# A change to a kernel

A Trainium2 kernel in raw Bass. Each change is traced through the code before it is run; then its result is given, and at the end why.

## The inputs

The reference program's inputs, by name, type and shape:

~~~text
L0_attn_a_x: float32 [2, 1024, 128]
L0_attn_a_Wq: float32 [128, 128]
L0_attn_a_Wk: float32 [128, 128]
L0_attn_a_Wv: float32 [128, 128]
L0_attn_a_Wo: float32 [128, 128]
L0_attn_a_lq1: float32 [8]
L0_attn_a_lk1: float32 [8]
L0_attn_a_lq2: float32 [8]
L0_attn_a_lk2: float32 [8]
L0_attn_b_Wq: float32 [128, 128]
L0_attn_b_Wk: float32 [128, 128]
L0_attn_b_Wv: float32 [128, 128]
L0_attn_b_Wo: float32 [128, 128]
L0_attn_b_omega: float32 [128, 64]
L0_attn_b_W1: float32 [128, 512]
L0_attn_b_b1: float32 [512]
L0_attn_b_W2: float32 [512, 128]
L0_attn_b_b2: float32 [128]
L0_attn_b_gamma: float32 [128]
L0_attn_b_beta: float32 [128]
L0_ffn_router_w: float32 [128, 8]
L0_ffn_router_b: float32 [8]
L0_ffn_expert_w: float32 [8, 128, 128]
L0_ffn_expert_b: float32 [8, 128]
~~~

## The kernel

This version passes the check below. Parts that the changes do not touch are left out, as marked.

~~~python
import math
from contextlib import ExitStack
import concourse.bass as bass
from concourse import mybir
PACE = 19
MT_AT = 15
ST_AT = 9
EARLY = 0
CLEARED = 5
P = 128
B, S, D = 2, 1024, 128
TOK = B * S
NT = TOK // P
TB = S // P
GT = 4
NG = NT // GT
W5 = GT * P
HEADS = 8
HD = D // HEADS // 2
VD = 2 * HD
NU = B * HEADS
SLOTS = 3
TERMS = 6
KROWS = TERMS * HD
ZROWS = 96
MROW = 96
PARTS = 3
LAMBDA_INIT = 0.8 - 0.6 * math.exp(-0.3 * 6)
ATT_EPS = 1e-5
LN_EPS = 1e-5
SCORE_SCALE = HD ** -0.5
OPERAND_BOUND = 4.0e18
MASKED = -3.0e38
AG = 12
BC = 20
NE = 8
COPIES = 12
OHR = COPIES * NE
LH, LD, LM = 2, 64, 128
LU = B * LH
FEAT_EPS = 1e-6
LN2_EPS = 1e6
VW = 96
FF = 512
FC = FF // P
fp32 = mybir.dt.float32
bf16 = mybir.dt.bfloat16
ALU = mybir.AluOpType
ACT = mybir.ActivationFunctionType
AX = mybir.AxisListType
A_GROUPS = [(i, (h,)) for i in (7, 6, 5, 4) for h in (0, 1)] + [(i, (0, 1)) for i in (3, 2, 1, 0)]
B_CHUNKS = []
for half in (0, 1):
    for kt in range(8 if half == 0 else 4):
        width = min(512, 128 * ((8 if half == 0 else 4) - kt))
        for heads in (((0,), (1,)) if width > 256 else ((0, 1),)):
            B_CHUNKS.append((half, kt, heads, width))
assert len(A_GROUPS) == AG and len(B_CHUNKS) == BC
MASKS = [(half, kt) for half in (0, 1) for kt in ((4, 5, 6, 7) if half == 0 else (0, 1, 2, 3))]
def last_chunk(half, kt):
    return max(c for c, (hf, k, _, _) in enumerate(B_CHUNKS) if (hf, k) == (half, kt))
def hybrid_kernel(nc, x_d, wqT_d, wkT_d, wvT_d, woT_d, lam_d, bwq_d, bwk_d, bwv_d, bwo_d, omT_d,
                  w1_d, b1_d, w2_d, b2_d, gam_d, bet_d, rw_d, rb_d, ew_d, eb_d, out_d):
    ctx = ExitStack()
    with ctx:
        def sb(name, shape, dt=fp32):
            return ctx.enter_context(nc.sbuf_tensor(name, shape, dt))
        def sem(name):
            return ctx.enter_context(nc.semaphore(name))
        X = sb("X", [P, NT, D])
        arena = sb("arena", [P, NU * 2 * W5])
        E = sb("E", [P, 12, 2, W5])
# ... lines 73 to 76 left out
        NM = sb("NM", [P, SLOTS, 2, 2, 4])
        MR = sb("MR", [P, SLOTS, 2, 2, 4])
        M3 = sb("M3", [P, SLOTS, 2, 2, PARTS, 4], bf16)
        MT = sb("MT", [24, SLOTS, 2, P], bf16)
        ident = sb("ident", [P, P])
# ... lines 82 to 84 left out
        half_c = sb("half_c", [P, NT])
# ... lines 86 to 88 left out
        lams = sb("lams", [P, 4])
# ... lines 90 to 106 left out
        b1 = sb("b1", [P, FC])
        w2 = sb("w2", [P, FC, D])
        b2 = sb("b2", [P, 1])
        gam = sb("gam", [P, D])
        bet = sb("bet", [P, D])
        ps = ctx.enter_context(nc.psum_tensor("ps", [P, 8, W5], fp32))
        def view(big, at, shape):
            n = 1
            for k in shape:
                n *= k
            flat = big[:, at:at + n]
            if len(shape) == 1:
                return flat
            names = "abcd"[:len(shape)]
            return flat.rearrange("p (" + " ".join(names) + ") -> p " + " ".join(names),
                                  **{c: k for c, k in zip(names[1:], shape[1:])})
        Ef = E[:, :, :, :].rearrange("p a b c -> p (a b c)")
        XN = view(arena, 0, [NT, D])
        XT = view(arena, 2048, [TOK])
        QSb = [view(arena, 4096, [2, S]), view(arena, 14336, [2, S])]
        QR = view(arena, 6144, [2, S])
        QP = view(arena, 8192, [3072]).bitcast(bf16).rearrange("p (q t s) -> p q t s", q=2, t=3)
        QP2 = view(arena, 11264, [3072]).bitcast(bf16).rearrange("p (q t s) -> p q t s", q=2, t=3)
        QPb = [QP, QP2]
        OT = arena
        OA = view(Ef, 0, [B, TB * HEADS * 2, 17])
        RL = view(Ef, 4352, [B, TB * HEADS * 2])
        TT = view(Ef, 4608, [B, TB * HEADS * 2, VD])
        DD = view(Ef, 8704, [B, TB * HEADS, VD])
        SQ = view(Ef, 10752, [TB * HEADS, VD])
        MS = sb("MS", [P, B, TB * HEADS])
        OTT = view(arena, 0, [TOK])
        FXN = view(arena, 2048, [NT, D])
        FXT = view(arena, 4096, [TOK])
        XM = view(arena, 6144, [4, W5])
        YT = view(arena, 8192, [2, W5])
        LG = sb("LG", [P, NG, GT, NE])
        LE = sb("LE", [P, NG, GT, NE])
        MX = sb("MX", [P, 5, NG, GT])
        OH = sb("OH", [P, 2, GT, COPIES, NE], bf16)
        OHT = sb("OHT", [OHR, 2, W5], bf16)
        BX = view(arena, 0, [NT, D])
        BXT = view(arena, 2048, [TOK])
        QKT = view(arena, 4096, [2, TOK])
        EQK = view(arena, 8192, [2, NT, LH, LM])
        KP = view(Ef, 0, [NT, LH, LM])
        QKPT = view(Ef, 4096, [2, NT, LH, P])
        VA = sb("VA", [P, NT, LH, VW])
        Vuf = Vu[:, :, :, :].rearrange("p u a b -> p (u a b)")
        ST = view(Vuf, 0, [TB - 1, LU, VW])
        AM = view(Vuf, 2688, [2, LU, P])
        AO = view(arena, 2048, [NT, D])
        QKSQ = view(arena, 2048, [2, W5])
        NN = sb("NN", [P, 2, NT, LH])
        RM = sb("RM", [P, 2, NT, LH])
        DN = sb("DN", [P, 2, LU])
        AOT = view(arena, 8192, [TOK])
        H2 = view(arena, 10240, [NT, D])
        HT = view(arena, 12288, [TOK])
        HID = view(arena, 4096, [FC, W5])
        UT = view(arena, 14336, [2, W5])
        def hid(g):
            return view(arena, 4096 + 2048 * (g % 2), [FC, W5])
        q_scr = nc.dram_tensor("q_scratch", [NU * 2 * KROWS, S], bf16, kind="Internal").ap()
        k_scr = nc.dram_tensor("k_scratch", [NU * 2 * KROWS, S], bf16, kind="Internal").ap()
# ... lines 172 to 183 left out
        s_oz = sem("operands_cleared")
# ... lines 185 to 202 left out
        s_m = [[sem(f"maxima_placed_{s}_{h}") for h in range(2)] for s in range(SLOTS)]
# ... lines 204 to 207 left out
        s_mt = sem("maxima_transposed")
        s_mte = sem("maxima_in_sbuf")
        s_b = sem("score_chunk_ready")
        s_exp = sem("chunk_exponentiated")
        s_mask = sem("diagonal_masked")
        s_pv = sem("outputs_accumulated")
        s_pve = sem("outputs_stored")
        s_vs = sem("values_staged")
        s_lamr = sem("lambda_ready")
        block = ctx.enter_context(nc.Block())
        s_oT = sem("out_transposed")
        s_oA = sem("out_collected")
        s_ms = sem("head_squares_summed")
        s_hr = sem("head_rstd_ready")
        s_hd = sem("heads_joined")
        s_hs = sem("heads_squared")
        s_hn = sem("heads_normalised")
        s_oT2 = sem("heads_transposed")
        s_oT2e = sem("heads_transposed_in_sbuf")
# ... lines 227 to 237 left out
        def _(sp):
            xv = x_d.rearrange("(t p) d -> p t d", p=P)
            for g in range(NG):
                sp.dma_start(X[:, g * GT:(g + 1) * GT, :], xv[:, g * GT:(g + 1) * GT, :]).then_inc(s_x[g], 16)
                if g == 1:
                    for i, w in enumerate((wqT_d, wkT_d, wvT_d, woT_d)):
                        sp.dma_start(wT[:, i, :], w).then_inc(s_w, 16)
            sp.dma_start(lamv[:, :, :], lam_d.rearrange("(o a) d -> o a d", o=1).broadcast_to([P, 4, HD])).then_inc(s_lam, 16)
            for k, w in enumerate((bwq_d, bwk_d, bwv_d, bwo_d)):
                sp.dma_start(bw[:, k, :], w).then_inc(s_w2, 16)
# ... lines 248 to 256 left out
            def write_operands(b):
                rows = [scr.rearrange("(b r t) s -> b r t s", b=B, t=TERMS)[b] for scr in (q_scr, k_scr)]
                for part, terms in enumerate(((0, 1, 2), (3, 4), (5,))):
                    sp.wait_ge(s_cut, 10 * b + (2, 4, 5)[part])
                    for t in terms:
                        sp.dma_start(rows[1][:, t, :], QPb[b][:, 1, part, :]).then_inc(s_scr[b], 16)
                sp.wait_ge(s_cut, 10 * b + 10)
                for t0, n in ((0, 3), (3, 2), (5, 1)):
                    sp.dma_start(rows[0][:, t0:t0 + n, :], QPb[b][:, 0, 0:n, :]).then_inc(s_scr[b], 16)
            def load_operands(w, slot):
                for scr, op in ((q_scr, Qop), (k_scr, Kop)):
                    sp.dma_start(op[0:KROWS, slot, :, :],
                                 scr[bass.ds(w * (2 * KROWS), 2 * KROWS), :].rearrange("(h r) s -> r h s", h=2)
                                 ).then_inc(s_ld[slot], 16)
            def place_maxima(slot, half):
                q0 = (1 - half) * W5
                for h in range(2):
                    sp.dma_start(Qop[MROW:MROW + PARTS, slot, h, q0:q0 + W5].rearrange("r (t q) -> r t q", t=4),
                                 MT[12 * h:12 * h + 12, slot, half, :]).then_inc(s_m[slot][half], 16)
# ... lines 276 to 282 left out
            def unit(u, s, load=True, ahead=True):
                sp.wait_ge(s_b, u * BC + 1)
                if load:
                    load_operands(u + 2, (s + 2) % SLOTS)
                sp.wait_ge(s_mte, 2 * u + 2)
                place_maxima(s, 1)
                if ahead:
                    sp.wait_ge(s_mte, 2 * u + 3)
                    place_maxima((s + 1) % SLOTS, 0)
# ... lines 292 to 306 left out
        def _(pool):
            chain = [0]
            def link(ins):
                chain[0] += 1
                ins.then_inc(s_pool, 1)
                pool.wait_ge(s_pool, chain[0])
# ... lines 313 to 317 left out
            def rsqrt(out, var, tmp, eps, scale, done):
                link(pool.tensor_scalar(tmp, var, scale, eps, ALU.mult, ALU.add))
                pool.tensor_tensor(out, tmp, half_c[:, 0:1].broadcast_to(tmp.shape) if len(tmp.shape) > 1 else tmp,
                                   ALU.pow).then_inc(done, 1)
            pool.wait_ge(s_cst, 2)
            for g in range(NG):
# ... lines 324 to 326 left out
                if g == 1:
                    pool.memset(Qop[:, :, :, :].bitcast(fp32), 0.0).then_inc(s_oz, 1)
            link(pool.memset(Kop[:, :, :, :], 1.0))
            pool.memset(Kop[0:ZROWS, :, :, :].bitcast(fp32), 0.0).then_inc(s_oz, 1)
            link(pool.memset(maskT[:, :], 1.0))
            link(pool.affine_select(out=maskT[:, :], in_=maskT[:, :], compare_op=ALU.is_ge, fill=0.0, base=0,
                                    pattern=[[1, P]], channel_multiplier=-1))
            link(pool.memset(maskA[:, :], 0.0))
            pool.affine_select(out=maskA[:, :], in_=maskA[:, :], compare_op=ALU.is_ge, fill=MASKED, base=0,
                               pattern=[[-1, P]], channel_multiplier=1).then_inc(s_oz, 1)
            pool.tensor_copy(identb[:, :], ident[:, :]).then_inc(s_oz, 1)
            pool.memset(E[:, 8 + 1, :, 0:P], 0.0).then_inc(s_pv, 3)
            pool.memset(Vu[:, :, :, VD:32], 0.0).then_inc(s_vs, 1)
            pool.wait_ge(s_vs, 1)
            pool.memset(Vu[:, :, :, VD:VD + 1], 1.0).then_inc(s_oz, 1)
            def wait(sm, value):
                pool.wait_ge(sm, value)
                pool.sem_inc(s_pass, 1)
            def split(n, slot, half):
                src = NM[:, slot, half, :, :]
                part = [M3[:, slot, half, :, k, :] for k in range(PARTS)]
                rem = MR[:, slot, half, :, :]
                pool.tensor_copy(part[0], src).then_inc(s_sstep, 1)
                wait(s_sstep, n * 3 + 1)
                pool.tensor_tensor(rem, src, part[0], ALU.subtract).then_inc(s_sstep, 1)
                wait(s_sstep, n * 3 + 2)
                pool.tensor_copy(part[1], rem).then_inc(s_sstep, 1)
                wait(s_sstep, n * 3 + 3)
                pool.tensor_tensor(part[2], rem, part[1], ALU.subtract).then_inc(s_split, 1)
            def stage_values(u, slot):
                pool.tensor_copy(Vs[:, slot, :, :].rearrange("p a b -> p (a b)"),
                                 Vu[:, :, :, :].rearrange("p u a b -> p (u a b)")[:, bass.ds(u * (TB * 32), TB * 32)]
                                 ).then_inc(s_vs, 1)
            def mask(u, j):
                half, kt = MASKS[j]
                q0 = P * (kt % 4)
                wait(s_exp, u * BC + (2 + last_chunk(half, kt) + 1))
                diag = E[:, half * 8 + kt, :, q0:q0 + P]
                pool.affine_select(out=diag, in_=diag, compare_op=ALU.is_ge, fill=0.0, base=0,
                                   pattern=[[0, 2], [1, P]], channel_multiplier=-1).then_inc(s_mask, 1)
# ... lines 367 to 387 left out
            pool.wait_ge(s_ve, NG)
            pool.wait_ge(s_oz, CLEARED)
            stage_values(0, 0)
            wait(s_max, 8)
            split(0, 0, 0)
            wait(s_max, AG)
            split(1, 0, 1)
            def unit(u, s, ahead=True):
                if ahead:
                    wait(s_pv, 2 * u + 1)
                    stage_values(u + 1, (s + 1) % SLOTS)
                mask(u, 0)
                mask(u, 1)
                if ahead:
                    wait(s_max, u * AG + AG + 8)
                    split(2 * u + 2, (s + 1) % SLOTS, 0)
                for j in range(2, 8):
                    mask(u, j)
                if ahead:
                    wait(s_max, u * AG + 2 * AG)
                    split(2 * u + 3, (s + 1) % SLOTS, 1)
            with pool.Fori(0, 5) as t:
                for s in range(SLOTS):
                    unit(t * SLOTS + s, s)
            unit(NU - 1, (NU - 1) % SLOTS, ahead=False)
            for b in range(B):
                pool.wait_ge(s_ms, b + 1)
                rsqrt(MS[:, b, :], MS[:, b, :], MS[:, b, :], ATT_EPS, 1.0 / VD, s_hr)
            def ffn_rstd(f, g):
                r = slice(g * GT, (g + 1) * GT)
                pool.wait_ge(f["var"], g + 1)
                rsqrt(rstd[:, r], mv[:, r, 1], ve[:, r], LN_EPS, 1.0, f["rstd"])
# ... lines 420 to 428 left out
            for t in range(NT):
                pool.wait_ge(la["ex"], 4 * (t + 1))
                pool.tensor_scalar(KP[:, t, :, :].rearrange("p a b -> p (a b)"),
                                   EQK[:, 1, t, :, :].rearrange("p a b -> p (a b)"), c, FEAT_EPS,
                                   ALU.mult, ALU.add).then_inc(la["kp"], 1)
            for g in range(NG):
                r = slice(g * GT, (g + 1) * GT)
# ... lines 436 to 440 left out
        def _(act):
            for g in range(NG):
# ... lines 443 to 452 left out
                for g2 in (2 * b, 2 * b + 1):
                    act.wait_ge(s_vp, g2 + 1)
                    if g2 == 0:
                        act.wait_ge(s_oz, CLEARED)
                    src = ps[:, 6 + g2 % 2, :].rearrange("p (t h d) -> p h t d", t=GT, h=HEADS)
                    dst = Vu[:, b * HEADS:(b + 1) * HEADS, (g2 % 2) * GT:(g2 % 2 + 1) * GT, 0:VD]
# ... lines 459 to 461 left out
            act.wait_ge(s_lsum, 1)
            act.activation(lams[:, 2:4], lams[:, 0:2], ACT.Exp).then_inc(s_act, 1)
            def exp_chunk(u, c):
                half, kt, heads, width = B_CHUNKS[c]
                act.wait_ge(s_b, u * BC + (1 + c + 1))
                if c in (0, 14):
                    act.wait_ge(s_pv, 2 * u + (half + 2))
                bank = 4 + c % 2
                dst = E[:, half * 8 + kt, heads[0]:heads[-1] + 1, W5 - width:W5]
                src = ps[:, bank, 0:len(heads) * width].rearrange("p (h q) -> p h q", h=len(heads))
                act.activation(dst, src, ACT.Exp).then_inc(s_exp, 1)
            def store_outputs(u, half):
                act.wait_ge(s_pv, 2 * u + (half + 4))
                act.copy(OT[:, bass.ds(u * (2 * W5) + half * W5, W5)], ps[:, 6, :]).then_inc(s_pve, 1)
            act.wait_ge(s_oz, CLEARED)
            act.activation(warm[:, 0:1], half_c[:, 0:1], ACT.Exp).then_inc(s_exp, 2)
            def unit(u, ahead=True):
                for c in range(EARLY, BC):
                    exp_chunk(u, c)
                    if c == 18:
                        store_outputs(u, 0)
                if ahead:
                    for c in range(EARLY):
                        exp_chunk(u + 1, c)
                store_outputs(u, 1)
            for c in range(EARLY):
                exp_chunk(0, c)
            act.sem_inc(s_pve, 1)
            with act.Fori(0, 5) as t:
                for s in range(SLOTS):
                    unit(t * SLOTS + s)
            unit(NU - 1, ahead=False)
            for b in range(B):
                act.wait_ge(s_hd, b + 1)
                if b:
                    act.wait_ge(s_ms, b)
                act.activation(SQ[:, :, :], DD[:, b, :, :], ACT.Square).then_inc(s_hs, 1)
            for g in range(NG):
                act.wait_ge(s_oT2, g + 1)
                act.copy(OTT[:, g * W5:(g + 1) * W5], ps[:, g % 2, :]).then_inc(s_oT2e, 1)
            def ffn_act(f):
                def head(g):
                    act.wait_ge(f["xt"], g + 1)
                    act.copy(FXT[:, g * W5:(g + 1) * W5], ps[:, 0, :]).then_inc(f["xte"], 1)
                    act.wait_ge(f["sub"], g + 1)
                    act.activation(LE[:, g, :, :], LG[:, g, :, :], ACT.Exp).then_inc(f["exp"], 1)
                    act.wait_ge(f["oht"], g + 1)
                    if g >= 2:
                        act.wait_ge(f["y"], g - 1)
                    act.copy(OHT[:, g % 2, :], ps[0:OHR, 1, 0:W5 // 2].bitcast(bf16)).then_inc(f["ohte"], 1)
                head(0)
                for g in range(NG):
# ... lines 514 to 516 left out
                    if g >= 2:
                        act.wait_ge(f["yt"], g - 1)
                    act.copy(YT[:, g % 2, :], ps[:, 5 + g % 2, :]).then_inc(f["ye"], 1)
            ffn_act(ffn[0])
            for g in range(NG):
# ... lines 522 to 539 left out
            def store_features(t):
                act.wait_ge(la["ft"], t + 1)
                act.activation(QKPT[:, :, t, :, :], ps[:, 6 + t % 2, :].rearrange("p (q h s) -> p q h s", q=2, h=LH),
                               ACT.Copy, scale=c_feat, bias=FEAT_EPS).then_inc(la["fte"], 1)
# ... lines 544 to 574 left out
        def _(pe):
            def transposes(bank, srcs, idn, done):
                for k, src in enumerate(srcs):
                    last = pe.transpose(ps[:, bank, k * P:(k + 1) * P], src, idn)
                last.then_inc(done, 1)
            def feature_transposes(t):
                pe.wait_ge(la["ex"], 4 * (t + 1))
                if t >= 2:
                    pe.wait_ge(la["fte"], t - 1)
                if t < 2:
                    pe.wait_ge(la["sq"], 2 * NG)
                for k in range(4):
                    last = pe.transpose(ps[:, 6 + t % 2, k * P:(k + 1) * P], EQK[:, k // 2, t, k % 2, :], ident[:, :])
                last.then_inc(la["ft"], 1)
# ... lines 589 to 614 left out
            def score_group(w, n, slot):
                i, heads = A_GROUPS[n]
                kk = P * (i + 1)
                first = 2 * (n % 2)
                for j, h in enumerate(heads):
                    if len(heads) == 1:
                        pieces = [(first, 0, 0, min(kk, W5))] + ([(first + 1, 0, W5, kk)] if kk > W5 else [])
                    elif kk > 256:
                        pieces = [(first + j, 0, 0, kk)]
                    else:
                        pieces = [(first, j * kk, 0, kk)]
                    for bank, at, k0, k1 in pieces:
                        diag = k1 == kk
                        pe.matmul(ps[:, bank, at:at + k1 - k0], Qop[0:ZROWS, slot, h, i * P:(i + 1) * P],
                                  Kop[0:ZROWS, slot, h, k0:k1], start=True, stop=not diag)
                        if diag:
                            last = pe.matmul(ps[:, bank, at + k1 - k0 - P:at + k1 - k0], identb[:, :], maskA[:, :],
                                             start=False, stop=True)
                last.then_inc(s_a, 1)
            def score_chunk(u, c, slot):
                half, kt, heads, width = B_CHUNKS[c]
                q1 = S if half == 0 else W5
                pe.wait_ge(s_exp, u * BC + (c + 1))
                for j, h in enumerate(heads):
                    last = pe.matmul(ps[:, 4 + c % 2, j * width:(j + 1) * width],
                                     Kop[0:MROW + PARTS, slot, h, kt * P:(kt + 1) * P],
                                     Qop[0:MROW + PARTS, slot, h, q1 - width:q1], start=True, stop=True)
                last.then_inc(s_b, 1)
            def outputs(u, half, kt0, slot):
                last_kt = 7 if half == 0 else 3
                pe.wait_ge(s_exp, u * BC + (2 + last_chunk(half, kt0 + 1) + 1))
                masked = [j for j, (hf, kt) in enumerate(MASKS) if hf == half and kt <= kt0 + 1]
                if masked:
                    pe.wait_ge(s_mask, u * 8 + (max(masked) + 1))
                if kt0 == 0:
                    pe.wait_ge(s_pve, 2 * u + (half + 1))
                    if half == 0:
                        pe.wait_ge(s_vs, u + 2)
                for kt in (kt0, kt0 + 1):
                    q0 = 0 if (half == 0 and kt < 4) or (half == 1 and kt == 1) else P * (kt % 4)
                    for h in (0, 1):
                        col = 32 * (2 * h + kt % 2)
                        last = pe.matmul(ps[col:col + 32, 6, q0:W5], Vs[:, slot, kt, :],
                                         E[:, half * 8 + kt, h, q0:W5], start=kt < 2, stop=kt >= last_kt - 1)
                if kt0 + 1 == last_kt:
                    last.then_inc(s_pv, 1)
            def transpose_maxima(n, slot, half):
                pe.wait_ge(s_split, n + 1)
                pe.wait_ge(s_mte, n)
                pe.transpose(ps[0:24, 7, 0:P // 2].bitcast(bf16),
                             M3[:, slot, half, :, :, :].rearrange("p a b c -> p (a b c)"),
                             identb[:, :]).then_inc(s_mt, 1)
            pe.wait_ge(s_ld[0], 32)
            pe.wait_ge(s_oz, CLEARED)
            pe.wait_ge(s_qke, 4 * B)
            for n in range(AG):
                if n >= 2:
                    pe.wait_ge(s_max, n - 1)
                score_group(0, n, 0)
            transpose_maxima(0, 0, 0)
            def first_chunks(u, turn, slot):
                pe.wait_ge(s_m[slot][0], 32 * turn)
                for c in range(EARLY):
                    score_chunk(u, c, slot)
            pe.sem_inc(s_b, 1)
            def unit(u, t, s, ahead=True):
                nxt = (s + 1) % SLOTS
                loads = t + 1 if s < 2 else t + 2
                given = 0
                for c in range(BC):
                    if c == 14:
                        pe.wait_ge(s_m[s][1], 32 * (t + 1))
                    if c >= EARLY:
                        score_chunk(u, c, s)
                    if ahead and given < AG and c * AG >= given * PACE:
                        if given == 0:
                            pe.wait_ge(s_ld[nxt], 32 * loads)
                        pe.wait_ge(s_max, u * AG + (AG + given - 1))
                        score_group(u, given, nxt)
                        given += 1
                    if c == 3:
                        transpose_maxima(2 * u + 1, s, 1)
                    if c == MT_AT and ahead:
                        transpose_maxima(2 * u + 2, nxt, 0)
                    for at, half, kt0 in ((5, 0, 0), (9, 0, 2), (14, 0, 4), (16, 0, 6), (19, 1, 0)):
                        if c == at:
                            outputs(u, half, kt0, s)
                if ahead:
                    while given < AG:
                        pe.wait_ge(s_max, u * AG + (AG + given - 1))
                        score_group(u, given, nxt)
                        given += 1
                if ahead:
                    first_chunks(u + 1, loads, nxt)
                outputs(u, 1, 2, s)
            first_chunks(0, 1, 0)
            with pe.Fori(0, 5) as t:
                for s in range(SLOTS):
                    unit(t * SLOTS + s, t, s)
            unit(NU - 1, 5, 0, ahead=False)
            for n in range(2 * NU):
                if n == 0:
                    pe.wait_ge(s_pve, 2 * NU + 1)
                if n >= 8:
                    pe.wait_ge(s_oA, n - 7)
                transposes(n % 8, [OT[:, n * W5 + k * P:n * W5 + (k + 1) * P] for k in range(4)], ident[:, :], s_oT)
            for g in range(NG):
                if g == 0:
                    pe.wait_ge(s_oA, 2 * NU)
                pe.wait_ge(s_hn, g // 2 + 1)
                if g >= 2:
                    pe.wait_ge(s_oT2e, g - 1)
                b = g // 2
                dd = DD[:, b, :, :].rearrange("p (t h) d -> p t (h d)", t=TB)
                transposes(g % 2, [dd[:, (g % 2) * GT + k, :] for k in range(GT)], ident[:, :], s_oT2)
                pe.wait_ge(s_oT2e, g + 1)
                for k in range(GT):
                    t = g * GT + k
# ... lines 733 to 736 left out
                def head_x(g):
                    pe.wait_ge(f["xn"], g + 1)
                    if g:
                        pe.wait_ge(f["xte"], g)
                    transposes(0, [FXN[:, g * GT + k, :] for k in range(GT)], ident[:, :], f["xt"])
                def head_router(g):
                    pe.wait_ge(f["xte"], g + 1)
                    if g:
                        pe.wait_ge(f["sub"], g)
                    for k in range(GT):
                        t = g * GT + k
                        last = pe.matmul(ps[:, 2, k * OHR:(k + 1) * OHR], FXT[:, t * P:(t + 1) * P], rw[:, :],
                                         start=True, stop=True)
                    last.then_inc(f["lg"], 1)
                def head_onehot(g):
                    pe.wait_ge(f["oh"], g + 1)
                    if g:
                        pe.wait_ge(f["ohte"], g)
                    bank = ps[0:OHR, 1, 0:W5 // 2].bitcast(bf16)
                    for k in range(GT):
                        last = pe.transpose(bank[:, k * P:(k + 1) * P],
                                            OH[:, g % 2, k, :, :].rearrange("p a b -> p (a b)"), identb[:, :])
                    last.then_inc(f["oht"], 1)
                def spread(g, e):
                    n = g * NE + e
                    if n >= 2:
                        pe.wait_ge(f["xm"], n - 1)
                    pe.matmul(ps[:, 3 + n % 2, :], sel[:, e, :], OHT[:, g % 2, :], start=True, stop=True
                              ).then_inc(f["g"], 1)
                def expert(g, e):
                    pe.wait_ge(f["xm"], g * NE + e + 1)
                    mm = pe.matmul(ps[:, 5 + g % 2, :], ew[:, e, :], XM[:, e % 4, :], start=False, stop=e == NE - 1)
                    mm.then_inc(f["y"] if e == NE - 1 else f["e"], 1)
# ... lines 770 to 842 left out
            def at_products(c):
                if c >= 2:
                    pe.wait_ge(la["ate"], c - 1)
                for j in range(LU):
                    t, h = (j // LH) * TB + c, j % LH
                    last = pe.matmul(ps[:, c % 2, j * P:(j + 1) * P], QKPT[:, 1, t, h, :], QKPT[:, 0, t, h, :],
                                     start=True, stop=True)
                last.then_inc(la["at"], 1)
# ... lines 851 to 911 left out
        def _(dve):
            chain = [0]
            def fence(ins):
                chain[0] += 1
                ins.then_inc(s_dve, 1)
                dve.wait_ge(s_dve, chain[0])
            def stats(tiles, src, done):
                for t in tiles:
                    last = dve.bn_stats(st[:, t, :], src(t))
                fence(last)
                for t in tiles:
                    last = dve.bn_aggr(mv[:, t, :], st[:, t, :])
                last.then_inc(done, 1)
            def normalise(tiles, dst, src, done):
                for t in tiles:
                    last = dve.tensor_scalar(dst(t), src(t), mv[:, t, 0:1], rstd[:, t:t + 1], ALU.subtract, ALU.mult)
                last.then_inc(done, 1)
# ... lines 929 to 942 left out
            fence(last)
            dve.tensor_reduce(lams[:, 0:2], lamw[:, :, :], AX.X, ALU.add).then_inc(s_lsum, 1)
            def cut(b, qk, step):
                QS, part = QSb[b], QPb[b]
                dve.wait_ge(s_cut, 5 * (2 * b + 1 - qk) + step) if step else dve.wait_ge(s_qke, 4 * b + 2 * qk + 2)
                if step == 0:
                    last = dve.tensor_scalar(QS[:, qk, :], QS[:, qk, :], OPERAND_BOUND, -OPERAND_BOUND, ALU.min, ALU.max)
                elif step == 1:
                    last = dve.tensor_copy(part[:, qk, 0, :], QS[:, qk, :])
                elif step == 2:
                    last = dve.tensor_tensor(QR[:, qk, :], QS[:, qk, :], part[:, qk, 0, :], ALU.subtract)
                elif step == 3:
                    last = dve.tensor_copy(part[:, qk, 1, :], QR[:, qk, :])
                else:
                    last = dve.tensor_tensor(part[:, qk, 2, :], QR[:, qk, :], part[:, qk, 1, :], ALU.subtract)
                last.then_inc(s_cut, 1)
# ... lines 959 to 961 left out
            dve.wait_ge(s_act, 1)
            fence(dve.tensor_tensor(lams[:, 0:1], lams[:, 3:4], lams[:, 2:3], ALU.subtract))
            fence(dve.tensor_scalar(lams[:, 1:2], lams[:, 0:1], 1.0, -LAMBDA_INIT, ALU.mult, ALU.add))
            def maximum(w, n, slot):
                i, heads = A_GROUPS[n]
                kk = P * (i + 1)
                first = 2 * (n % 2)
                dve.wait_ge(s_a, w * AG + (n + 1))
                out = NM[:, slot, 0 if i >= 4 else 1, heads[0]:heads[-1] + 1, i % 4]
                if len(heads) == 1:
                    src = ps[:, first:first + 2, :].rearrange("p b c -> p (b c)")[:, 0:kk]
                elif kk > 256:
                    src = ps[:, first:first + 2, 0:kk]
                else:
                    src = ps[:, first, 0:2 * kk].rearrange("p (h k) -> p h k", h=2)
                dve.tensor_reduce(out, src, AX.X, ALU.max, negate=True).then_inc(s_max, 1)
            def store_maxima(n, slot, half):
                dve.wait_ge(s_mt, n + 1)
                dve.tensor_copy(MT[:, slot, half, :], ps[0:24, 7, 0:P // 2].bitcast(bf16)).then_inc(s_mte, 1)
            for n in range(AG):
                maximum(0, n, 0)
            store_maxima(0, 0, 0)
            def unit(u, s, ahead=True, cuts=()):
                nxt = (s + 1) % SLOTS
                cuts = list(cuts)
                for n in range(AG):
                    if ahead:
                        maximum(u + 1, n, nxt)
                    if n % 3 == 1 and cuts:
                        cut(1, *cuts.pop(0))
                    if n == 2:
                        store_maxima(2 * u + 1, s, 1)
                    if n == ST_AT and ahead:
                        store_maxima(2 * u + 2, nxt, 0)
            steps = [(qk, step) for qk in (1, 0) for step in range(5)]
            for u in range(SLOTS):
                unit(u, u, cuts=steps[4 * u:4 * u + 4])
            with dve.Fori(1, 5) as t:
                for s in range(SLOTS):
                    unit(t * SLOTS + s, s)
            unit(NU - 1, (NU - 1) % SLOTS, ahead=False)
            oa = OA[:, :, :, :].rearrange("p b (t u h) e -> p b t u h e", t=TB, u=HEADS)
            for n in range(2 * NU):
                u, half = n // 2, n % 2
                dve.wait_ge(s_oT, n + 1)
                t0 = 4 if half == 0 else 0
                src = ps[:, n % 8, :].rearrange("p (c h k e) -> p c h e k", c=4, h=2, k=2)[:, :, :, 0:17, :]
                dve.tensor_reduce(oa[:, u // HEADS, t0:t0 + 4, u % HEADS, :, :], src, AX.X, ALU.add
                                  ).then_inc(s_oA, 1)
            dve.wait_ge(s_oA, 2 * NU)
            for b in range(B):
                fence(dve.reciprocal(RL[:, b, :], OA[:, b, :, 16]))
                odd = RL[:, b, :].rearrange("p (n h) -> p n h", h=2)[:, :, 1]
                fence(dve.tensor_scalar(odd, odd, lams[:, 1:2], None, ALU.mult))
                fence(dve.tensor_tensor(TT[:, b, :, :], OA[:, b, :, 0:VD],
                                        RL[:, b, :].rearrange("p (n o) -> p n o", o=1).broadcast_to([P, TB * HEADS * 2, VD]),
                                        ALU.mult))
                tt = TT[:, b, :, :].rearrange("p (n h) d -> p n h d", h=2)
                dve.tensor_tensor(DD[:, b, :, :], tt[:, :, 0, :], tt[:, :, 1, :], ALU.add).then_inc(s_hd, 1)
            for b in range(B):
                dve.wait_ge(s_hs, b + 1)
                dve.tensor_reduce(MS[:, b, :], SQ[:, :, :], AX.X, ALU.add).then_inc(s_ms, 1)
            for b in range(B):
                dve.wait_ge(s_hd, b + 1)
                dve.wait_ge(s_hr, b + 1)
                fence(dve.tensor_scalar(RL[:, b, 0:TB * HEADS], MS[:, b, :], 1.0 - LAMBDA_INIT, None, ALU.mult))
                dve.tensor_tensor(DD[:, b, :, :], DD[:, b, :, :],
                                  RL[:, b, 0:TB * HEADS].rearrange("p (n o) -> p n o", o=1).broadcast_to([P, TB * HEADS, VD]),
                                  ALU.mult).then_inc(s_hn, 1)
            for g in range(NG):
                dve.wait_ge(s_wo, g + 1)
                xg = X[:, g * GT:(g + 1) * GT, :].rearrange("p a b -> p (a b)")
                dve.tensor_tensor(xg, ps[:, 2 + g, :], xg, ALU.add).then_inc(s_x1, 1)
            def ffn_dve(f, before):
                def head_steps(g):
                    tiles = range(g * GT, (g + 1) * GT)
                    def ln():
                        stats(tiles, lambda t: X[:, t, :], f["var"])
                    def norm():
                        dve.wait_ge(f["var"], g + 1)
                        dve.wait_ge(f["rstd"], g + 1)
                        normalise(tiles, lambda t: FXN[:, t, :], lambda t: X[:, t, :], f["xn"])
                    def b4(a):
                        return a.rearrange("p (t o) -> p t o", o=1).broadcast_to([P, GT, NE])
                    def logits():
                        dve.wait_ge(f["lg"], g + 1)
                        src = ps[:, 2, 0:GT * OHR].rearrange("p (t e) -> p t e", t=GT)[:, :, 0:NE]
                        fence(dve.tensor_tensor(LG[:, g, :, :], src,
                                                rb[:, :].rearrange("p (o e) -> p o e", o=1).broadcast_to([P, GT, NE]),
                                                ALU.add))
                        fence(dve.tensor_reduce(MX[:, 0, g, :], LG[:, g, :, :], AX.X, ALU.max))
                        dve.tensor_tensor(LG[:, g, :, :], LG[:, g, :, :], b4(MX[:, 0, g, :]), ALU.subtract
                                          ).then_inc(f["sub"], 1)
# ... lines 1055 to 1131 left out
            def causal(c):
                dve.wait_ge(la["at"], c + 1)
                if c >= 2:
                    dve.wait_ge(la["o"], c - 1)
                dve.tensor_tensor(AM[:, c % 2, :, :], ps[:, c % 2, :].rearrange("p (j q) -> p j q", j=LU), mt4,
                                  ALU.mult).then_inc(la["ate"], 1)
# ... lines 1138 to 1181 left out
def kernel(**inputs):
# ... lines 1183 to 1202 left out
    for name, arr in arrays:
        arr = _np.ascontiguousarray(arr)
        feed[name] = arr
        args.append(nc.dram_tensor(name, arr.shape, _mybir.dt.from_np(arr.dtype), kind="ExternalInput").ap())
    args.append(nc.dram_tensor("out", (TOK, D), _mybir.dt.float32, kind="ExternalOutput").ap())
# ... lines 1208 to 1211 left out
~~~

## The check

Each version is built for the chip and then run in the instruction-level simulator with its race detector on. The run must end, and the outputs must be finite and agree with the reference within bounds. A version can fail by a data race, a semaphore race, a deadlock, NaN or inf, wrong values, a read of memory that it has not written, or a refusal by the build. The simulator fills memory that was never written with NaN and refuses most reads of bytes that still belong to an earlier tile.

## Change 1, to the kernel above

~~~diff
--- before.py
+++ after.py
@@ -6,7 +6,7 @@
 MT_AT = 15
 ST_AT = 9
 EARLY = 0
-CLEARED = 5
+CLEARED = 6
 P = 128
 B, S, D = 2, 1024, 128
 TOK = B * S
@@ -27,6 +27,10 @@
 PARTS = 3
 LAMBDA_INIT = 0.8 - 0.6 * math.exp(-0.3 * 6)
 ATT_EPS = 1e-5
+HEAD_GAIN = 1.0 - LAMBDA_INIT
+HEADS_AT = 64
+HEADS_C = 1
+INVERT_AT = 1
 LN_EPS = 1e-5
 SCORE_SCALE = HD ** -0.5
 OPERAND_BOUND = 4.0e18
@@ -107,6 +111,7 @@
         b1 = sb("b1", [P, FC])
         w2 = sb("w2", [P, FC, D])
         b2 = sb("b2", [P, 1])
+        pick = sb("pick", [P, 2 * (VD + 1)])
         gam = sb("gam", [P, D])
         bet = sb("bet", [P, D])
         ps = ctx.enter_context(nc.psum_tensor("ps", [P, 8, W5], fp32))
@@ -128,14 +133,15 @@
         QP = view(arena, 8192, [3072]).bitcast(bf16).rearrange("p (q t s) -> p q t s", q=2, t=3)
         QP2 = view(arena, 11264, [3072]).bitcast(bf16).rearrange("p (q t s) -> p q t s", q=2, t=3)
         QPb = [QP, QP2]
-        OT = arena
-        OA = view(Ef, 0, [B, TB * HEADS * 2, 17])
-        RL = view(Ef, 4352, [B, TB * HEADS * 2])
-        TT = view(Ef, 4608, [B, TB * HEADS * 2, VD])
-        DD = view(Ef, 8704, [B, TB * HEADS, VD])
-        SQ = view(Ef, 10752, [TB * HEADS, VD])
-        MS = sb("MS", [P, B, TB * HEADS])
-        OTT = view(arena, 0, [TOK])
+        OT = view(arena, 2048, [2, W5])
+        TT = view(arena, 3072, [TB, 2, VD])
+        OD = view(arena, 3328, [TB, VD])
+        SQ = view(arena, 3456, [TB, VD])
+        RL = view(arena, 3584, [TB, 2])
+        MS = view(arena, 3600, [2, TB])
+        MV = view(arena, 3616, [TB])
+        DD = view(arena, 0, [TB, NU * VD])
+        OTT = view(arena, 14336, [TOK])
         FXN = view(arena, 2048, [NT, D])
         FXT = view(arena, 4096, [TOK])
         XM = view(arena, 6144, [4, W5])
@@ -215,12 +221,11 @@
         s_vs = sem("values_staged")
         s_lamr = sem("lambda_ready")
         block = ctx.enter_context(nc.Block())
-        s_oT = sem("out_transposed")
-        s_oA = sem("out_collected")
-        s_ms = sem("head_squares_summed")
-        s_hr = sem("head_rstd_ready")
-        s_hd = sem("heads_joined")
-        s_hs = sem("heads_squared")
+        s_hp = sem("heads_as_tokens")
+        s_hq = sem("head_sums_inverted")
+        s_ht = sem("heads_divided")
+        s_hs = sem("head_squares_summed")
+        s_hstep = sem("head_step")
         s_hn = sem("heads_normalised")
         s_oT2 = sem("heads_transposed")
         s_oT2e = sem("heads_transposed_in_sbuf")
@@ -339,6 +344,12 @@
             pool.memset(Vu[:, :, :, VD:32], 0.0).then_inc(s_vs, 1)
             pool.wait_ge(s_vs, 1)
             pool.memset(Vu[:, :, :, VD:VD + 1], 1.0).then_inc(s_oz, 1)
+            link(pool.memset(pick[:, :], 0.0))
+            for n in range(4):
+                cols = pick[:, (n // 2) * (VD + 1):(n // 2 + 1) * (VD + 1)]
+                last = pool.affine_select(out=cols, in_=cols, compare_op=ALU.not_equal, fill=1.0, base=-32 * n,
+                                          pattern=[[-1, VD + 1]], channel_multiplier=1)
+                last.then_inc(s_oz, 1) if n == 3 else link(last)
             def wait(sm, value):
                 pool.wait_ge(sm, value)
                 pool.sem_inc(s_pass, 1)
@@ -392,10 +403,26 @@
             split(0, 0, 0)
             wait(s_max, AG)
             split(1, 0, 1)
-            def unit(u, s, ahead=True):
+            def heads(w):
+                wait(s_ht, w + 1)
+                pool.tensor_tensor(OD, TT[:, :, 0, :], TT[:, :, 1, :], ALU.add).then_inc(s_hstep, 1)
+                wait(s_hstep, 4 * w + 1)
+                pool.tensor_tensor(SQ, OD, OD, ALU.mult).then_inc(s_hstep, 1)
+                wait(s_hs, w + 1)
+                pool.tensor_scalar(MV, MS[:, 0, :], HEAD_GAIN ** -2 / VD, HEAD_GAIN ** -2 * ATT_EPS, ALU.mult, ALU.add
+                                   ).then_inc(s_hstep, 1)
+                wait(s_hstep, 4 * w + 3)
+                pool.tensor_tensor(MS[:, 1, :], MV, half_c[:, 0:TB], ALU.pow).then_inc(s_hstep, 1)
+                wait(s_hstep, 4 * w + 4)
+                dst = DD[:, :, bass.ds(w * VD, VD)]
+                pool.tensor_tensor(dst, OD, MS[:, 1, :].rearrange("p (t o) -> p t o", o=1).broadcast_to([P, TB, VD]),
+                                   ALU.mult).then_inc(s_hn, 1)
+            def unit(u, s, ahead=True, first=False):
                 if ahead:
                     wait(s_pv, 2 * u + 1)
                     stage_values(u + 1, (s + 1) % SLOTS)
+                if not first:
+                    heads(u - 1)
                 mask(u, 0)
                 mask(u, 1)
                 if ahead:
@@ -406,13 +433,13 @@
                 if ahead:
                     wait(s_max, u * AG + 2 * AG)
                     split(2 * u + 3, (s + 1) % SLOTS, 1)
-            with pool.Fori(0, 5) as t:
+            for s in range(SLOTS):
+                unit(s, s, first=s == 0)
+            with pool.Fori(1, 5) as t:
                 for s in range(SLOTS):
                     unit(t * SLOTS + s, s)
             unit(NU - 1, (NU - 1) % SLOTS, ahead=False)
-            for b in range(B):
-                pool.wait_ge(s_ms, b + 1)
-                rsqrt(MS[:, b, :], MS[:, b, :], MS[:, b, :], ATT_EPS, 1.0 / VD, s_hr)
+            heads(NU - 1)
             def ffn_rstd(f, g):
                 r = slice(g * GT, (g + 1) * GT)
                 pool.wait_ge(f["var"], g + 1)
@@ -470,32 +497,26 @@
                 dst = E[:, half * 8 + kt, heads[0]:heads[-1] + 1, W5 - width:W5]
                 src = ps[:, bank, 0:len(heads) * width].rearrange("p (h q) -> p h q", h=len(heads))
                 act.activation(dst, src, ACT.Exp).then_inc(s_exp, 1)
-            def store_outputs(u, half):
+            def store_outputs(u, half, first):
                 act.wait_ge(s_pv, 2 * u + (half + 4))
-                act.copy(OT[:, bass.ds(u * (2 * W5) + half * W5, W5)], ps[:, 6, :]).then_inc(s_pve, 1)
+                if not first:
+                    act.wait_ge(s_hp, u)
+                act.copy(OT[:, half, :], ps[:, 6, :]).then_inc(s_pve, 1)
             act.wait_ge(s_oz, CLEARED)
             act.activation(warm[:, 0:1], half_c[:, 0:1], ACT.Exp).then_inc(s_exp, 2)
-            def unit(u, ahead=True):
-                for c in range(EARLY, BC):
+            def unit(u, first=False):
+                for c in range(BC):
                     exp_chunk(u, c)
                     if c == 18:
-                        store_outputs(u, 0)
-                if ahead:
-                    for c in range(EARLY):
-                        exp_chunk(u + 1, c)
-                store_outputs(u, 1)
-            for c in range(EARLY):
-                exp_chunk(0, c)
+                        store_outputs(u, 0, first)
+                store_outputs(u, 1, first)
             act.sem_inc(s_pve, 1)
-            with act.Fori(0, 5) as t:
+            for s in range(SLOTS):
+                unit(s, first=s == 0)
+            with act.Fori(1, 5) as t:
                 for s in range(SLOTS):
                     unit(t * SLOTS + s)
-            unit(NU - 1, ahead=False)
-            for b in range(B):
-                act.wait_ge(s_hd, b + 1)
-                if b:
-                    act.wait_ge(s_ms, b)
-                act.activation(SQ[:, :, :], DD[:, b, :, :], ACT.Square).then_inc(s_hs, 1)
+            unit(NU - 1)
             for g in range(NG):
                 act.wait_ge(s_oT2, g + 1)
                 act.copy(OTT[:, g * W5:(g + 1) * W5], ps[:, g % 2, :]).then_inc(s_oT2e, 1)
@@ -672,20 +693,25 @@
                     pe.wait_ge(s_max, n - 1)
                 score_group(0, n, 0)
             transpose_maxima(0, 0, 0)
-            def first_chunks(u, turn, slot):
-                pe.wait_ge(s_m[slot][0], 32 * turn)
-                for c in range(EARLY):
-                    score_chunk(u, c, slot)
+            def head_products(w):
+                pe.wait_ge(s_pve, 2 * w + 3)
+                for t in range(TB):
+                    half, q = (1, t) if t < 4 else (0, t - 4)
+                    last = pe.matmul(ps[:, 7, HEADS_AT + t * 2 * (VD + 1):HEADS_AT + (t + 1) * 2 * (VD + 1)],
+                                     OT[:, half, q * P:(q + 1) * P], pick[:, :], start=True, stop=True)
+                last.then_inc(s_hp, 1)
             pe.sem_inc(s_b, 1)
-            def unit(u, t, s, ahead=True):
+            def unit(u, t, s, ahead=True, first=False):
                 nxt = (s + 1) % SLOTS
                 loads = t + 1 if s < 2 else t + 2
                 given = 0
+                pe.wait_ge(s_m[s][0], 32 * (t + 1))
                 for c in range(BC):
                     if c == 14:
                         pe.wait_ge(s_m[s][1], 32 * (t + 1))
-                    if c >= EARLY:
-                        score_chunk(u, c, s)
+                    score_chunk(u, c, s)
+                    if c == HEADS_C and not first:
+                        head_products(u - 1)
                     if ahead and given < AG and c * AG >= given * PACE:
                         if given == 0:
                             pe.wait_ge(s_ld[nxt], 32 * loads)
@@ -704,29 +730,26 @@
                         pe.wait_ge(s_max, u * AG + (AG + given - 1))
                         score_group(u, given, nxt)
                         given += 1
-                if ahead:
-                    first_chunks(u + 1, loads, nxt)
                 outputs(u, 1, 2, s)
-            first_chunks(0, 1, 0)
-            with pe.Fori(0, 5) as t:
+            pe.wait_ge(s_lamr, 1)
+            for s in range(SLOTS):
+                unit(s, 0, s, first=s == 0)
+            with pe.Fori(1, 5) as t:
                 for s in range(SLOTS):
                     unit(t * SLOTS + s, t, s)
             unit(NU - 1, 5, 0, ahead=False)
-            for n in range(2 * NU):
-                if n == 0:
-                    pe.wait_ge(s_pve, 2 * NU + 1)
-                if n >= 8:
-                    pe.wait_ge(s_oA, n - 7)
-                transposes(n % 8, [OT[:, n * W5 + k * P:n * W5 + (k + 1) * P] for k in range(4)], ident[:, :], s_oT)
-            for g in range(NG):
-                if g == 0:
-                    pe.wait_ge(s_oA, 2 * NU)
-                pe.wait_ge(s_hn, g // 2 + 1)
+            def head_transposes(g):
+                pe.wait_ge(s_hn, 8 * (g // 2) + 8)
                 if g >= 2:
                     pe.wait_ge(s_oT2e, g - 1)
                 b = g // 2
-                dd = DD[:, b, :, :].rearrange("p (t h) d -> p t (h d)", t=TB)
-                transposes(g % 2, [dd[:, (g % 2) * GT + k, :] for k in range(GT)], ident[:, :], s_oT2)
+                transposes(g % 2, [DD[:, (g % 2) * GT + k, b * P:(b + 1) * P] for k in range(GT)], ident[:, :], s_oT2)
+            pe.wait_ge(s_exp, 2 + NU * BC)
+            head_products(NU - 1)
+            head_transposes(0)
+            for g in range(NG):
+                if g + 1 < NG:
+                    head_transposes(g + 1)
                 pe.wait_ge(s_oT2e, g + 1)
                 for k in range(GT):
                     t = g * GT + k
@@ -962,6 +985,9 @@
             dve.wait_ge(s_act, 1)
             fence(dve.tensor_tensor(lams[:, 0:1], lams[:, 3:4], lams[:, 2:3], ALU.subtract))
             fence(dve.tensor_scalar(lams[:, 1:2], lams[:, 0:1], 1.0, -LAMBDA_INIT, ALU.mult, ALU.add))
+            dve.wait_ge(s_oz, CLEARED)
+            dve.tensor_scalar(pick[:, VD + 1:2 * VD + 1], pick[:, VD + 1:2 * VD + 1], lams[:, 1:2], None, ALU.mult
+                              ).then_inc(s_lamr, 1)
             def maximum(w, n, slot):
                 i, heads = A_GROUPS[n]
                 kk = P * (i + 1)
@@ -981,12 +1007,32 @@
             for n in range(AG):
                 maximum(0, n, 0)
             store_maxima(0, 0, 0)
-            def unit(u, s, ahead=True, cuts=()):
+            hv = ps[:, 7, HEADS_AT:HEADS_AT + TB * 2 * (VD + 1)].rearrange("p (t h e) -> p t h e", t=TB, h=2)
+            def invert_sums(w):
+                dve.wait_ge(s_hp, w + 1)
+                dve.reciprocal(RL, hv[:, :, :, VD]).then_inc(s_hq, 1)
+            def divide(w, first):
+                dve.wait_ge(s_hq, w + 1)
+                if not first:
+                    dve.wait_ge(s_hstep, 4 * w - 3)
+                dve.tensor_tensor(TT, hv[:, :, :, 0:VD],
+                                  RL.rearrange("p t (h o) -> p t h o", o=1).broadcast_to([P, TB, 2, VD]),
+                                  ALU.mult).then_inc(s_ht, 1)
+            def sum_squares(w):
+                dve.wait_ge(s_hstep, 4 * w + 2)
+                dve.tensor_reduce(MS[:, 0, :], SQ, AX.X, ALU.add).then_inc(s_hs, 1)
+            def unit(u, s, ahead=True, cuts=(), first=0):
                 nxt = (s + 1) % SLOTS
                 cuts = list(cuts)
                 for n in range(AG):
                     if ahead:
                         maximum(u + 1, n, nxt)
+                    if n == INVERT_AT and first != 1:
+                        invert_sums(u - 1)
+                    if n == INVERT_AT + 1 and first != 1:
+                        divide(u - 1, first == 2)
+                    if n == INVERT_AT + 3 and first != 1:
+                        sum_squares(u - 1)
                     if n % 3 == 1 and cuts:
                         cut(1, *cuts.pop(0))
                     if n == 2:
@@ -995,39 +1041,14 @@
                         store_maxima(2 * u + 2, nxt, 0)
             steps = [(qk, step) for qk in (1, 0) for step in range(5)]
             for u in range(SLOTS):
-                unit(u, u, cuts=steps[4 * u:4 * u + 4])
+                unit(u, u, cuts=steps[4 * u:4 * u + 4], first=u + 1)
             with dve.Fori(1, 5) as t:
                 for s in range(SLOTS):
                     unit(t * SLOTS + s, s)
             unit(NU - 1, (NU - 1) % SLOTS, ahead=False)
-            oa = OA[:, :, :, :].rearrange("p b (t u h) e -> p b t u h e", t=TB, u=HEADS)
-            for n in range(2 * NU):
-                u, half = n // 2, n % 2
-                dve.wait_ge(s_oT, n + 1)
-                t0 = 4 if half == 0 else 0
-                src = ps[:, n % 8, :].rearrange("p (c h k e) -> p c h e k", c=4, h=2, k=2)[:, :, :, 0:17, :]
-                dve.tensor_reduce(oa[:, u // HEADS, t0:t0 + 4, u % HEADS, :, :], src, AX.X, ALU.add
-                                  ).then_inc(s_oA, 1)
-            dve.wait_ge(s_oA, 2 * NU)
-            for b in range(B):
-                fence(dve.reciprocal(RL[:, b, :], OA[:, b, :, 16]))
-                odd = RL[:, b, :].rearrange("p (n h) -> p n h", h=2)[:, :, 1]
-                fence(dve.tensor_scalar(odd, odd, lams[:, 1:2], None, ALU.mult))
-                fence(dve.tensor_tensor(TT[:, b, :, :], OA[:, b, :, 0:VD],
-                                        RL[:, b, :].rearrange("p (n o) -> p n o", o=1).broadcast_to([P, TB * HEADS * 2, VD]),
-                                        ALU.mult))
-                tt = TT[:, b, :, :].rearrange("p (n h) d -> p n h d", h=2)
-                dve.tensor_tensor(DD[:, b, :, :], tt[:, :, 0, :], tt[:, :, 1, :], ALU.add).then_inc(s_hd, 1)
-            for b in range(B):
-                dve.wait_ge(s_hs, b + 1)
-                dve.tensor_reduce(MS[:, b, :], SQ[:, :, :], AX.X, ALU.add).then_inc(s_ms, 1)
-            for b in range(B):
-                dve.wait_ge(s_hd, b + 1)
-                dve.wait_ge(s_hr, b + 1)
-                fence(dve.tensor_scalar(RL[:, b, 0:TB * HEADS], MS[:, b, :], 1.0 - LAMBDA_INIT, None, ALU.mult))
-                dve.tensor_tensor(DD[:, b, :, :], DD[:, b, :, :],
-                                  RL[:, b, 0:TB * HEADS].rearrange("p (n o) -> p n o", o=1).broadcast_to([P, TB * HEADS, VD]),
-                                  ALU.mult).then_inc(s_hn, 1)
+            invert_sums(NU - 1)
+            divide(NU - 1, False)
+            sum_squares(NU - 1)
             for g in range(NG):
                 dve.wait_ge(s_wo, g + 1)
                 xg = X[:, g * GT:(g + 1) * GT, :].rearrange("p a b -> p (a b)")
~~~

### Trace

1. The diff, in order.
 - `CLEARED` 5 to 6; new `HEAD_GAIN`, `HEADS_AT = 64`, `HEADS_C`, `INVERT_AT`; new SBUF `pick` [P, 34].
 - Arena views: OT 2048 (two halves), TT 3072, OD 3328, SQ 3456, RL 3584, MS 3600, MV 3616, DD 0, OTT 14336.
 - Six head semaphores go; `s_hp`, `s_hq`, `s_ht`, `s_hs`, `s_hstep` come.
 - Pool builds `pick` and runs `heads(w)` in each unit; first three units are unrolled.
 - ACT stores into a two-half OT, waiting on `s_hp`.
 - PE adds `head_products` into bank 7 from column 64, waits `s_m` at unit start, and drops the final OT transposes.
 - DVE scales `pick`, and adds `invert_sums`, `divide`, `sum_squares`.

2. Does `s_oz` reach 6? Qop, Kop, maskA, identb and the Vu ones give 5; the n == 3 select on `pick` gives 6. Closed by `last.then_inc(s_oz, 1) if n == 3`.

3. Is `pick` right? The select fills 1 where p - j - 32n = 0, so row 32n+j holds column j of block n//2, for j = 0..16. `outputs` puts head h, parity kt%2 at row `32 * (2 * h + kt % 2)`, so n = 0,1 sum head 0 and n = 2,3 head 1. DVE scales columns 17..32 by `lams[:, 1:2]`, leaving column 33, the denominator, unscaled. PE waits `s_lamr` 1 before any unit. Bank use is 64 + 8*34 = 336 of 512 columns, legal.

4. Arena lifetimes. OT covers old XT. ACT stores only after `s_pv`, behind PE's projections on the same in-order queue. DD covers XN, whose reads precede units. OTT covers QSb[1]: the ten cuts of b=1 are finished in DVE units 0..2, and OTT is written after `s_oT2`, far later. FXN covers OT through MV, but DVE reaches ffn after `s_wo` NG, which needs `s_hn` 16. These close.

5. OT reuse. `s_pve` starts at 1 and rises 2 per unit, so after unit w it is 2w+3, exactly what `head_products(w)` awaits. The next store waits `s_hp` >= u, meaning products 0..u-1 are complete. For u = 0 that wait is skipped and nothing old exists. Last: w = 15 awaits 33 = 1+32. Closed.

6. Head steps. Pool's four `s_hstep` increments per w make 4w+1..4w+4; DVE `sum_squares` waits 4w+2, after SQ. `divide` waits 4w-3, the add of w-1 that read TT. For w = 0 `first == 2` skips it. Pool's MV waits `s_hs` w+1. The values are OD * (var*gain^-2 + ...)^-0.5, the old gain folded in, given that half_c holds the exponent `rsqrt` already uses. Every increment of each semaphore comes from one engine in order. Closed.

7. Deadlock? Pool in unit u waits `s_ht` u, needing DVE n=2, which needs group 2 of the next unit, issued at c=4 (48 >= 38). `sum_squares` after n=4 needs group 4 at c=7 (84 >= 76). Until c=7 PE needs `outputs` at c=5: `s_vs` u+2, staged before `heads`, and no mask. Masks are first needed at c=14. `transpose_maxima(2u+1)` needs a split made in Pool unit u-1. No cycle. The last unit needs no groups and runs through.

8. Bank 7 is now shared: `transpose_maxima` writes `ps[0:24, 7, 0:P // 2]`, `head_products` writes columns 64..335, and DVE reads both parts. Does `head_products(u-1)` collide with the earlier `store_maxima(2u)`? PE opens unit u with `pe.wait_ge(s_m[s][0], 32 * (t + 1))`; that placement followed `s_mte` for maxima 2u. Ordered. DVE's `divide(u-2)` came before that store in DVE order, so it is covered too.

9. Does `transpose_maxima(2u+1)`, at c=3, stay apart from DVE's reads of the products? Take u=1. PE: c=0 group 0 of unit 2; c=1 chunk 1 and `head_products(0)`; c=2 group 1 (24 >= 19); c=3 chunk 3, no group (36 < 38), then the transpose. It waits `s_split` >= 4 and `s_mte` >= 3. The split comes from Pool unit 0; `s_mte` 3 is DVE's n=9 of unit 0. Neither follows DVE unit 1's head work.

10. DVE unit 1: maximum 0, maximum 1 (needs group 1, c=2), then `invert_sums(0)` with `s_hp` 1, reading `hv[:, :, :, VD]` on all partitions of bank 7. Could another wait order it before the transpose? PE's `s_max` waits up to c=3 are 23 and 24, both maxima from DVE unit 0. Chunk 3 waits on ACT's exp of chunk 1, and exp never waits on this reciprocal. `s_hq` is awaited by DVE alone. Could the reciprocal be ordered after the transpose? Its waits are group 1 and `s_hp`, both from PE work issued before c=3. So nothing orders the two in either direction.

11. `divide(0)` follows maximum 2, whose group 2 is issued at c=4 after the transpose. The Trainium skill says matmuls complete in program order, so that read is ordered. In unit 15 there are no maxima: both `invert_sums(14)` and `divide(14)` can meet `transpose_maxima(31)`, whose waits (`s_split` 32, `s_mte` 31) come from unit 14. The c=15 transpose waits `s_mte` 2u+2, stored after the divide; ordered.

12. Do disjoint columns save it? The transpose occupies columns 0..63 of partitions 0..23; the reciprocal reads columns 80 onward of partitions 0..127. The bytes are disjoint, but bank and quadrant 0 are common. The Trainium skill's PSUM page says a TensorE write and a VectorE read in one bank and quadrant collide even at different addresses, and must be semaphore-guarded by bank × quadrant. The separation by `HEADS_AT` therefore does not close it.

13. End of kernel. `pe.wait_ge(s_exp, 2 + NU * BC)` frees banks 4 and 5; the last `s_m` wait implies the stored maxima are out of bank 7, and maxima of banks 0..3 were consumed before the splits. Left-out ffn lines do not bear on the finding.

14. Arithmetic, counts, lifetimes and progress all hold. The remaining fault is the unordered pair in bank 7, first possible in unit 1: PE's `transpose_maxima(3)` against DVE's `invert_sums(0)`. It is a missing order on every schedule, though actual overlap depends on time. The forecast is a PSUM bank conflict reported as a race; the main doubt is whether the detector judges by bank or by bytes.

Verdict before the run: it fails with a data race (chance of passing: 30 in 100).

### Result

The version failed with a data race.

~~~text
PsumBankConflict: PSUM bank conflict (core 0): DVE READ(ps) and the earlier PE WRITE(ps) both use PSUM bank 7, partitions 0-31, and nothing orders them: the earlier instruction is PE instruction #190 and engine DVE is only synchronized with PE instructions through #188.
Prior Instruction I-2325 :  PE Matmult wait:S[maxima_in_sbuf]>=3 out=[dt.bfloat16@ps_set+7168:[[8192, 24], [1, 128]]] in=[dt.bfloat16@identb_set:[[128, 128], [1, 128]], dt.bfloat16@M3_set+72:[[144, 128], [1, 24]]] start_tensor_calc=True stop_tensor_calc=True is_transpose=True tile_size=(128, 32) tile_position=(0, 0)  update:S[maxima_transposed]++1
Current Instruction I-4682 : DVE Reciprocal wait:S[heads_as_tokens]>=1 out=[dt.float32@arena_set+3584:[[16384, 128], [1, 16]]] in=[dt.float32@ps_set+3664:[[4096, 128], [17, 16]]]  update:S[head_sums_inverted]++1
~~~

## Trying a fix

Steps 9 to 12 found this. PE instruction #190 is `transpose_maxima(3)`, which awaits `s_mte` 3; the DVE Reciprocal is `invert_sums(0)`, synchronized only through #188. PE must await `s_ht`, and `divide`, unordered alongside it in unit 15, must no longer need group 2, issued after the transpose.

~~~diff
--- before.py
+++ after.py
@@ -31,5 +31,5 @@
 HEADS_AT = 64
 HEADS_C = 1
-INVERT_AT = 1
+INVERT_AT = 0
 LN_EPS = 1e-5
 SCORE_SCALE = HD ** -0.5
@@ -720,4 +720,6 @@
                         given += 1
                     if c == 3:
+                        if not first:
+                            pe.wait_ge(s_ht, u)
                         transpose_maxima(2 * u + 1, s, 1)
                     if c == MT_AT and ahead:
~~~

After divide u-1, `s_ht` reaches u, so both product reads precede the c=3 transpose. The new risk is a deadlock: `divide` now follows maximum 1, whose group is issued at c=2, and products come at c=1, so the wait can be met. `sum_squares` moves to n=3, fed by group 3 at c=5, before `outputs`. Unit 15 needs no groups. A second fault hidden behind this one remains possible. Chance of passing: 84 in 100.

The patched version passed the check.

The run confirms that `pe.wait_ge(s_ht, u)` with `INVERT_AT = 0` orders the pair and ends without a deadlock; the patched version was not run on a chip. The patch cures the fault. It gives up the freedom of PE to pass c=3 while `divide(u-1)` is pending. The same wait before a transpose moved to c=4, behind group 2, is another place by the code.

## Why change 1 failed

The Trainium skill's page "PSUM — Partial Sum Buffer" decides the case: accesses of two engines to one bank and quadrant need an order, even at disjoint columns. Before the change, the unit loop used bank 7 only for the transposed maxima, and `s_mt` and `s_mte` ordered each write against DVE's read of it.

On a chip the result would be harmed if the accesses overlapped: that page measured PSUM_COLLISION and wrong reads.

The trace in hindsight. Steps 9, 10 and 12 hold and decided it. The message settles the doubt in step 14: the detector judges by bank and partitions, not by bytes. Step 11 also named `divide(14)` against the transpose in unit 15, which the patched version orders by the same `s_ht` wait. Step 13 mentions left-out ffn lines but does not rest on them.

To carry over. When a change places a second user in spare columns of a PSUM bank, check each engine's reads and writes of that bank and quadrant against every other engine's reads and writes of it, for a semaphore path in one direction or the other.
